# Expert routing, a selective state scan and gated expert matmuls

A Trainium2 kernel in raw Bass, and a series of changes to it. Each change is traced through the code, then its result is given.

The kernel runs four stages, each a block of engine programs ordered against one another by explicit semaphores. `route_stage` normalises tiles of 128 tokens, selects 8 of 32 experts on vector, and lets Pool scatter token entries into `table`. `scan_stage` runs a convolution, projections and a recurrence over chunks of 512 columns, and `plan_stage` turns the expert counts into block starts. `expert_stage` loops over NB blocks: sync streams six weight chunks through three `stage` buffers, scalar and vector split them into `w_hi` and `w_lo`, tensor runs the gate, up and down products, and Pool gathers rows and adds results into `out`. Several semaphores get a head start by `sem_inc`, so that the waits of the first block pass.

## The inputs

The reference program's inputs, by name, type and shape:

~~~text
L0_attn_feat_patch: float32 [2, 4096, 1024]
L0_attn_ln_w: float32 [1024]
L0_attn_ln_b: float32 [1024]
L0_attn_in_proj_W: float32 [96, 1024]
L0_attn_conv_w: float32 [96, 1, 3]
L0_attn_conv_b: float32 [96]
L0_attn_x_proj_W: float32 [38, 96]
L0_attn_dt_proj_W: float32 [96, 6]
L0_attn_dt_proj_b: float32 [96]
L0_attn_A_log: float32 [96, 16]
L0_attn_D_param: float32 [96]
L0_attn_out_proj_W: float32 [1024, 96]
L0_ffn_router_w: float32 [1024, 32]
L0_ffn_router_bias: float32 [32]
L0_ffn_w_gate: float32 [32, 1024, 512]
L0_ffn_w_up: float32 [32, 1024, 512]
L0_ffn_w_down: float32 [32, 512, 1024]
L0_ffn_sw_gate: float32 [1024, 1024]
L0_ffn_sw_up: float32 [1024, 1024]
L0_ffn_sw_down: float32 [1024, 1024]
~~~

## The kernel

This version passes the check below. Parts that the changes do not touch are left out, as marked.

~~~python
import concourse.bass as bass
from concourse import mybir
from contextlib import ExitStack
F32 = mybir.dt.float32
F32R = mybir.dt.float32r
BF16 = mybir.dt.bfloat16
I32 = mybir.dt.int32
U32 = mybir.dt.uint32
ALU = mybir.AluOpType
ACT = mybir.ActivationFunctionType
AX = mybir.AxisListType
P = 128
H = 1024
KH = H // P
E, G, TKG, K = 32, 8, 4, 8
EG = E // G
I = 512
KI = I // P
SH = 2
D, N, R = 96, 16, 6
PG = P // N
NG = D // PG
C = 512
J = C // P
EPS = 1e-5
ROUTED_SCALE = 2.5
NCH = 6
NST = 3
WC = 2048
class Steps:
    def __init__(self, eng, sem, base=0):
        self.eng, self.sem, self.base, self.n = eng, sem, base, 0
    def __call__(self, ins):
        self.n += 1
        ins.then_inc(self.sem, 1)
        self.eng.wait_ge(self.sem, self.base + self.n)
def bc(ap, axis, shape):
    return ap.unsqueeze(axis).to_broadcast(shape)
def route_stage(nc, t_all, batches, io, slots_all):
    (x, xn_d, base_d, out, table, rw, ipw, lnw, lnb, rbias, zT, cnt_base) = io
    T, B = t_all, batches
    TPB = T // B // P
    NT = T // P
    LP = T // B + 2
    FILL = 512
    SLOTS = slots_all
    with ExitStack() as ctx:
        def sb(name, shape, dt=F32):
            return ctx.enter_context(nc.sbuf_tensor(name, shape, dt))
        def pb(name, shape, dt=F32):
            return ctx.enter_context(nc.psum_tensor(name, shape, dt))
        def sem(name):
            return ctx.enter_context(nc.semaphore(name))
# ... lines 54 to 115 left out
        rank = pb("rank", [P, 512])
        zp = pb("zp", [P, 512])
        const_loaded = sem("const_loaded")
        iotas = sem("iotas")
        fills = sem("fills")
        wprep = sem("wprep")
        sums_done = sem("sums_done")
        route_ready = sem("route_ready")
        x_loaded = [sem(f"x_loaded{i}") for i in range(2)]
        xn_ready = sem("xn_ready")
# ... lines 126 to 150 left out
        FILLS = 16 * (E * T // (P * FILL) + SH + 3)
        @block.sync
        def _(sp):
            sp.dma_start(wcat[:, :, 0:E], rw.rearrange("(k p) e -> p k e", p=P)).then_inc(const_loaded, 16)
            sp.dma_start(wraw[:], ipw.rearrange("(k p) d -> p k d", p=P)).then_inc(const_loaded, 16)
            sp.dma_start(lnw_sb[:], lnw).then_inc(const_loaded, 16)
            sp.dma_start(lnb_sb[:], lnb).then_inc(const_loaded, 16)
            sp.dma_start(bias_b[:], rbias.partition_broadcast(P)).then_inc(const_loaded, 16)
            sp.wait_ge(iotas, 4)
            rows = P * FILL
            for c in range(E * T // rows):
                sp.dma_start(table[c * rows:(c + 1) * rows].rearrange("(p f) w -> p f w", p=P),
                             fill[:]).then_inc(fills, 16)
            sp.dma_start(table[(E + SH) * T:SLOTS], fill[0:1]).then_inc(fills, 16)
            for s in range(SH):
                sp.dma_start(table[(E + s) * T:(E + s + 1) * T].rearrange("(p f) w -> p f w", p=P),
                             shared_fill[:]).then_inc(fills, 16)
            sp.dma_start(xn_d[T:T + P], zero_row[:]).then_inc(fills, 16)
            sp.dma_start(out[T:T + P], zero_row[:]).then_inc(fills, 16)
            def load(t, i, s):
                sp.wait_ge(x_free, s)
                sp.dma_start(xt[i][:], x[bass.ds(t * P, P)]).then_inc(x_loaded[i], 16)
            def store(t, i, s):
                sp.wait_ge(xn_ready, s)
                sp.dma_start(xn_d[bass.ds(t * P, P)], xn[i][:]).then_inc(xn_stored[i], 16)
                sp.wait_ge(base_ready, s)
                sp.dma_start(base_d[bass.ds(t * P, P)], bs[i][:]).then_inc(bs_stored[i], 16)
            sp.dma_start(xt[0][:], x[0:P]).then_inc(x_loaded[0], 16)
            sp.dma_start(xt[1][:], x[P:2 * P]).then_inc(x_loaded[1], 16)
            with sp.Fori(0, NT // 2 - 1) as i:
                for q in range(2):
                    store(i * 2 + q, q, i * 2 + q + 1)
                    load(i * 2 + q + 2, q, i * 2 + q + 1)
            for q in range(2):
                store(T // P - 2 + q, q, T // P - 1 + q)
            for q in range(2):
                sp.wait_ge(xn_stored[q], 16 * (NT // 2))
                sp.wait_ge(bs_stored[q], 16 * (NT // 2))
        @block.gpsimd
        def _(pool):
# ... lines 191 to 207 left out
            pool.affine_select(out=ident[:], in_=ident[:], compare_op=ALU.not_equal, fill=1.0, base=0,
                               pattern=[[-1, P]], channel_multiplier=1).then_inc(iotas, 1)
            pool.wait_ge(fills, FILLS)
            def base(t1, i, n):
                pool.wait_ge(xn_ready, t1)
                pool.wait_ge(bs_stored[i], n) if n is not None else None
                pool.tensor_tensor(bs[i][:], xt[i][:], xn[i][:], ALU.add).then_inc(base_ready, 1)
                pool.wait_ge(base_ready, t1)
                pool.sem_inc(x_free, 1)
            def scatter(t1, i):
                pool.wait_ge(payload_ready, t1)
                pool.wait_ge(fills, FILLS)
                for j in range(K):
                    pool.indirect_dma_start(
                        out=table, out_offset=bass.IndirectOffsetOnAxis(ap=slot8[i][:, j:j + 1], axis=0),
                        in_=payload[i][:, j, :], in_offset=None).then_inc(scattered[i], 16)
            def inverse_root(t1, var, rstd_, ready, made):
                pool.wait_ge(ready, t1)
                pool.wait_ge(fills, FILLS)
                pool.tensor_tensor(rstd_[:], var[:, 1:2], minus_half[:], ALU.pow).then_inc(made, 1)
            inverse_root(1, mv[0], rstd[0], var_ready, rstd_ready)
            base(1, 0, None)
            inverse_root(2, mv[1], rstd[1], var_ready, rstd_ready)
            inverse_root(1, mv2[0], rs2[0], var2_ready, rstd2_ready)
            base(2, 1, None)
            with pool.Fori(0, NT // 2 - 1) as i:
                for q in range(2):
# ... lines 235 to 243 left out
        @block.scalar
        def _(act):
            act.sem_inc(tp_free, 2)
            act.sem_inc(zp_free, 1)
            def evacuate(t1, i):
                for h in range(2):
                    act.wait_ge(tp_ready, t1 * 2 - 1 + h)
                    nc.scalar.activation(xnT[i][:, h * 4:h * 4 + 4], tp[h][:], ACT.Copy).then_inc(tp_free, 1)
            def choose(t1, i, b, tb):
                act.wait_ge(lg_ready, t1)
                nc.scalar.activation(score[i][:], lg[i][:, 0:E], ACT.Sigmoid).then_inc(score_ready, 1)
                act.wait_ge(zp_ready, t1)
                nc.scalar.activation(zT[0:D, bass.ds(b * LP + tb * P + 1, P)], zp[0:D, 0:P], ACT.Copy)\
                    .then_inc(zp_free, 1)
            with act.Fori(0, B) as b:
                t0 = b * TPB
                evacuate(t0 + 1, 0)
                with act.Fori(0, TPB // 2 - 1) as i:
                    t = t0 + i * 2
                    evacuate(t + 2, 1)
                    choose(t + 1, 0, b, i * 2)
                    evacuate(t + 3, 0)
                    choose(t + 2, 1, b, i * 2 + 1)
                evacuate(t0 + TPB, 1)
                choose(t0 + TPB - 1, 0, b, TPB - 2)
                choose(t0 + TPB, 1, b, TPB - 1)
        @block.tensor
        def _(pe):
            pe.wait_ge(wprep, 1)
            for k in range(KH):
                nc.tensor.matmul(lg[0][:, 0:D], ones_f[:], wcat[:, k, E:E + D], start=k == 0, stop=k == KH - 1)
            for k in range(KH):
                last = nc.tensor.matmul(lg[1][:, 0:D], ones_f[:], wlnb[:, k], start=k == 0, stop=k == KH - 1)
            last.then_inc(sums_done, 1)
            pe.wait_ge(iotas, 5)
            pe.wait_ge(route_ready, 1)
            def transposes(t1, i):
                pe.wait_ge(xn_ready, t1)
                for h in range(2):
                    pe.wait_ge(tp_free, t1 * 2 - 1 + h)
                    for k in range(4):
                        last = nc.tensor.transpose(tp[h][:, k], xn[i][:, (h * 4 + k) * P:(h * 4 + k + 1) * P],
                                                   ident[:])
                    last.then_inc(tp_ready, 1)
            def project(t1, i):
                pe.wait_ge(tp_free, t1 * 2 + 2)
                pe.wait_ge(lg_free, t1)
                for k in range(KH):
                    last = nc.tensor.matmul(lg[i][:, 0:E + D], xnT[i][:, k], wcat[:, k], start=k == 0,
                                            stop=k == KH - 1)
                last.then_inc(lg_ready, 1)
            def rest(t1, i):
                pe.wait_ge(z_ready, t1)
                pe.wait_ge(zp_free, t1)
                nc.tensor.transpose(zp[0:D, 0:P], z[i][:], ident[:]).then_inc(zp_ready, 1)
                pe.wait_ge(sel_ready, t1)
                pe.wait_ge(rank_free, t1)
                nc.tensor.matmul(rank[:, 0:E], tri[:], sel[i][:], start=True, stop=True)
                nc.tensor.matmul(rank[:, E:2 * E], ones_b[:], sel[i][:], start=True, stop=True)\
                    .then_inc(rank_ready, 1)
            with pe.Fori(0, B) as b:
                t0 = b * TPB
                transposes(t0 + 1, 0)
                project(t0 + 1, 0)
                with pe.Fori(0, TPB // 2 - 1) as i:
                    t = t0 + i * 2
                    transposes(t + 2, 1)
                    project(t + 2, 1)
                    rest(t + 1, 0)
                    transposes(t + 3, 0)
                    project(t + 3, 0)
                    rest(t + 2, 1)
                transposes(t0 + TPB, 1)
                project(t0 + TPB, 1)
                rest(t0 + TPB - 1, 0)
                rest(t0 + TPB, 1)
        @block.vector
        def _(dve):
# ... lines 322 to 334 left out
            dve.wait_ge(sums_done, 1)
            v.tensor_scalar(neg_s[:], lg[0][:, 0:D], -1.0, None, ALU.mult)
            step(v.tensor_copy(c_b[:], lg[1][:, 0:D]))
            dve.sem_inc(route_ready, 1)
            dve.sem_inc(lg_free, 2)
            LN = 4
            RT = 23
            def stats(t, i, n):
                s = Steps(dve, ln_step, t * LN)
                dve.wait_ge(x_loaded[i], n)
                v.bn_stats(st[:, 0], xt[i][:, 0:512])
                s(v.bn_stats(st[:, 1], xt[i][:, 512:1024]))
                s(v.bn_aggr(mv[i][:], st[:].rearrange("p a b -> p (a b)")))
                v.tensor_scalar(mv[i][:, 1:2], mv[i][:, 1:2], EPS, None, ALU.add).then_inc(var_ready, 1)
            def norm(t, i, stored):
                s = Steps(dve, ln_step, t * LN + 2)
                dve.wait_ge(rstd_ready, t + 1)
                if stored is not None:
                    dve.wait_ge(xn_stored[i], stored)
                    dve.wait_ge(base_ready, t - 1)
                v.tensor_scalar(xn[i][:], xt[i][:], mv[i][:, 0:1], rstd[i][:], ALU.subtract, ALU.mult)\
                    .then_inc(xn_ready, 1)
                dve.wait_ge(xn_ready, t + 1)
                v.bn_stats(st2[:, 0], xn[i][:, 0:512])
                s(v.bn_stats(st2[:, 1], xn[i][:, 512:1024]))
                s(v.bn_aggr(mv2[i][:], st2[:].rearrange("p a b -> p (a b)")))
                v.tensor_scalar(mv2[i][:, 1:2], mv2[i][:, 1:2], EPS, None, ALU.add).then_inc(var2_ready, 1)
                assert s.n == LN - 2
            def route(t, i, done):
                s = Steps(dve, rt_step, t * RT)
                dve.wait_ge(score_ready, t + 1)
                dve.wait_ge(rstd2_ready, t + 1)
                s(v.scalar_tensor_tensor(out=zpre[:], in0=neg_s[:], scalar=mv2[i][:, 0:1], in1=lg[i][:, E:E + D],
                                         op0=ALU.mult, op1=ALU.add))
                dve.sem_inc(lg_free, 1)
                v.scalar_tensor_tensor(out=z[i][:], in0=zpre[:], scalar=rs2[i][:], in1=c_b[:],
                                       op0=ALU.mult, op1=ALU.add).then_inc(z_ready, 1)
                s(v.tensor_tensor(biased[:], score[i][:], bias_b[:], ALU.add))
                b4 = biased[:].rearrange("p (g a b) -> p g a b", g=G, b=2)
                v.tensor_tensor(mx[:], b4[:, :, :, 0], b4[:, :, :, 1], ALU.max)
                s(v.tensor_tensor(mn[:], b4[:, :, :, 0], b4[:, :, :, 1], ALU.min))
                v.tensor_tensor(top1[:], mx[:, :, 0], mx[:, :, 1], ALU.max)
                v.tensor_tensor(m2[:], mx[:, :, 0], mx[:, :, 1], ALU.min)
                s(v.tensor_tensor(m3[:], mn[:, :, 0], mn[:, :, 1], ALU.max))
                s(v.tensor_tensor(m2[:], m2[:], m3[:], ALU.max))
                s(v.tensor_tensor(gs[:], top1[:], m2[:], ALU.add))
                dve.wait_ge(route_ready, 1)
                s(v.max(g8[:], gs[:]))
                dve.wait_ge(route_ready, 1)
                s(v.max_index(gi[:], g8[:], gs[:]))
                s(v.tensor_copy(gif[:], gi[:]))
                s(v.tensor_tensor(gcmp[:], bc(iota_e[:, 0:G], 2, [P, G, TKG]),
                                  bc(gif[:, 0:TKG], 1, [P, G, TKG]), ALU.is_equal))
                s(v.tensor_reduce(gmask[:], gcmp[:], AX.X, ALU.add))
                s(v.tensor_tensor(masked[:].rearrange("p (g a) -> p g a", g=G),
                                  biased[:].rearrange("p (g a) -> p g a", g=G),
                                  bc(gmask[:], 2, [P, G, EG]), ALU.mult))
                dve.wait_ge(route_ready, 1)
                s(v.max(v8[:], masked[:]))
                dve.wait_ge(route_ready, 1)
                s(v.max_index(i8[:], v8[:], masked[:]))
                s(v.tensor_copy(i8f[:], i8[:]))
                s(v.tensor_tensor(oh[:], bc(iota_e[:], 1, [P, K, E]), bc(i8f[:], 2, [P, K, E]), ALU.is_equal))
                with nc.allow_low_precision(reason="sums of one-hot rows are 0 or 1"):
                    v.tensor_reduce(sel[i][:], oh[:].rearrange("p k e -> p e k"), AX.X, ALU.add)\
# ... lines 400 to 411 left out
                v.tensor_tensor(cnt_base[:], rank[:, E:2 * E], cnt_base[:], ALU.add)
                v.tensor_scalar(tid[:], tid[:], float(P), None, ALU.add).then_inc(rank_free, 1)
                s(v.tensor_tensor(prod[:], oh[:], bc(slotrow[:], 1, [P, K, E]), ALU.mult))
                s(v.tensor_reduce(slotf[:], prod[:], AX.X, ALU.add))
                dve.wait_ge(rank_free, t + 2)
                v.tensor_copy(slot8[i][:], slotf[:]).then_inc(payload_ready, 1)
                assert s.n == RT, s.n
            stats(0, 0, 16)
# ... lines 420 to 433 left out
def scan_stage(nc, t_all, batches, io):
    (base_d, out, zT, convw, convb, xpT, xpB, xpC, dtT, dtb, alog, dpar, opT) = io
    T, B = t_all, batches
    CPB = T // B // C
    LP = T // B + 2
    with ExitStack() as ctx:
        def sb(name, shape, dt=F32):
            return ctx.enter_context(nc.sbuf_tensor(name, shape, dt))
        def pb(name, shape, dt=F32):
            return ctx.enter_context(nc.psum_tensor(name, shape, dt))
        def sem(name):
            return ctx.enter_context(nc.semaphore(name))
# ... lines 446 to 481 left out
        yp = pb("yp", [P, 512])
        op = [pb(f"op{i}", [P, 512]) for i in range(2)]
        loaded = sem("loaded")
        consts = sem("consts")
        a_ready = sem("a_ready")
        conv_ready = sem("conv_ready")
        u_ready = sem("u_ready")
# ... lines 489 to 511 left out
        def _(sp):
            for dst, src in ((cw, convw), (cb, convb), (w_dt, xpT), (w_B, xpB), (w_C, xpC), (w_dtp, dtT),
                             (b_dt, dtb), (a_log, alog), (dp, dpar), (w_o, opT)):
                sp.dma_start(dst[:], src).then_inc(loaded, 16)
            with sp.Fori(0, chunks) as c:
                for j in range(J):
                    sp.dma_start(bs[j][:], base_d[bass.ds(c * C + j * P, P)]).then_inc(base_in[j], 16)
                for j in range(J):
                    sp.wait_ge(op_free, c * (2 * J) + 2 * j + 4)
                    sp.dma_start(out[bass.ds(c * C + j * P, P)], bs[j][:]).then_inc(base_out, 16)
                sp.wait_ge(base_out, c * (16 * J) + 16 * J)
        @block.gpsimd
        def _(pool):
            g = nc.gpsimd
            g.memset(spread[:], 1.0)
            g.memset(gather[:], 1.0).then_inc(consts, 1)
            pool.wait_ge(consts, 1)
            g.affine_select(out=spread[:], in_=spread[:], compare_op=ALU.is_ge, fill=0.0, base=0,
                            pattern=[[P, NG], [1, P]], channel_multiplier=-N)
            g.affine_select(out=gather[:], in_=gather[:], compare_op=ALU.is_ge, fill=0.0, base=0,
                            pattern=[[P, NG], [-N, D]], channel_multiplier=1).then_inc(consts, 1)
            pool.wait_ge(consts, 2)
            g.affine_select(out=spread[:], in_=spread[:], compare_op=ALU.is_ge, fill=0.0, base=N - 1,
                            pattern=[[-P, NG], [-1, P]], channel_multiplier=N)
            g.affine_select(out=gather[:], in_=gather[:], compare_op=ALU.is_ge, fill=0.0, base=N - 1,
                            pattern=[[-P, NG], [N, D]], channel_multiplier=-1).then_inc(consts, 1)
            pool.wait_ge(consts, 3)
            pool.sem_inc(hc_ready, 0 + 2)
            with pool.Fori(0, chunks) as c:
                for q in range(NG):
                    pool.wait_ge(scan_done, c * NG + q + 1)
                    pool.wait_ge(y_acc, c * NG + q + 1)
                    g.tensor_tensor(hc[q % 2][:], hs[q % 2][:], Cs[:], ALU.mult).then_inc(hc_ready, 1)
        @block.scalar
        def _(act):
            a = nc.scalar
            act.wait_ge(loaded, 160)
            a.activation(a_neg[:], a_log[:], ACT.Exp).then_inc(a_ready, 1)
            act.wait_ge(a_ready, 2)
            with act.Fori(0, chunks) as c:
                act.wait_ge(conv_ready, c + 1)
                a.activation(u[:], conv[:], ACT.Silu, bias=cb[:]).then_inc(u_ready, 1)
                act.wait_ge(proj_ready, c * 2 + 1)
                a.activation(dr[:], proj[0:R], ACT.Copy)
                a.activation(Bs[:], op[0][:], ACT.Copy)
                a.activation(Cs[:], op[1][:], ACT.Copy).then_inc(bc_ready, 1)
                act.wait_ge(pre_ready, c + 1)
                a.activation(ab[:], pre[:], ACT.Abs).then_inc(act_sp, 1)
                act.wait_ge(act_sp, c * 3 + 1)
                a.activation(ex[:], ab[:], ACT.Exp, scale=-1.0).then_inc(act_sp, 1)
                act.wait_ge(act_sp, c * 3 + 2)
                a.activation(ln[:], ex[:], ACT.Ln, bias=1.0).then_inc(act_sp, 1)
                for q in range(NG):
                    act.wait_ge(rep_ready, c * NG + q + 1)
                    act.wait_ge(dA_free, c * NG + q + 1)
                    a.activation(dA[q % 2][:], rep_d[q % 2][:], ACT.Exp, scale=a_neg[:, q:q + 1])\
                        .then_inc(dA_ready, 1)
        @block.tensor
        def _(pe):
            m = nc.tensor.matmul
            pe.wait_ge(loaded, 160)
            pe.wait_ge(consts, 3)
            pe.sem_inc(y_acc, 2)
            with pe.Fori(0, chunks) as c:
                pe.wait_ge(u_ready, c + 1)
                pe.wait_ge(op_free, c * (2 * J) + 2)
                m(proj[0:R], w_dt[:], u[:], start=True, stop=True)
                m(op[0][:], w_B[:], u[:], start=True, stop=True)
                m(op[1][:], w_C[:], u[:], start=True, stop=True).then_inc(proj_ready, 1)
                pe.wait_ge(bc_ready, c + 1)
                m(proj[0:D], w_dtp[:], dr[:], start=True, stop=True).then_inc(proj_ready, 1)
                pe.wait_ge(delta_ready, c + 1)
                def spread_to(q):
                    pe.wait_ge(dA_ready, c * NG + q + 1)
                    pe.wait_ge(dBu_ready, c * NG + q + 1)
                    m(rep_d[q % 2][:], spread[:, q], delta[:], start=True, stop=True)
                    m(rep_u[q % 2][:], spread[:, q], du[:], start=True, stop=True).then_inc(rep_ready, 1)
                spread_to(0)
                spread_to(1)
                for q in range(NG):
                    pe.wait_ge(hc_ready, c * NG + q + 3)
                    m(yp[0:D], gather[:, q], hc[q % 2][:], start=q == 0, stop=q == NG - 1).then_inc(y_acc, 1)
                    if q + 2 < NG:
                        spread_to(q + 2)
                pe.wait_ge(y_ready, c + 1)
                for j in range(J):
                    for h in range(2):
                        pe.wait_ge(op_free, c * (2 * J) + 2 * j + h + 1)
                        m(op[h][:], yT[:, j * P:(j + 1) * P], w_o[:, h * 512:(h + 1) * 512], start=True,
                          stop=True).then_inc(op_ready, 1)
        @block.vector
        def _(dve):
            v = nc.vector
            dve.wait_ge(a_ready, 1)
            v.tensor_scalar(a_neg[:], a_neg[:], -1.0, None, ALU.mult).then_inc(a_ready, 1)
            dve.wait_ge(loaded, 160)
            dve.sem_inc(dBu_ready, 2)
            dve.sem_inc(dA_ready, 2)
            dve.sem_inc(op_free, 2)
            dve.sem_inc(dA_free, 2)
            ST = 12
            with dve.Fori(0, B) as b:
                v.memset(state[:], 0.0).then_inc(state_set, 1)
                dve.wait_ge(state_set, b + 1)
                with dve.Fori(0, CPB) as cc:
                    c = b * CPB + cc
                    col = b * LP + cc * C
                    s = Steps(dve, dve_step, c * ST)
                    s(v.tensor_scalar(conv[:], zT[0:D, bass.ds(col, C)], cw[:, 0:1], None, ALU.mult))
                    s(v.scalar_tensor_tensor(out=conv[:], in0=zT[0:D, bass.ds(col + 1, C)], scalar=cw[:, 1:2],
                                             in1=conv[:], op0=ALU.mult, op1=ALU.add))
                    v.scalar_tensor_tensor(out=conv[:], in0=zT[0:D, bass.ds(col + 2, C)], scalar=cw[:, 2:3],
                                           in1=conv[:], op0=ALU.mult, op1=ALU.add).then_inc(conv_ready, 1)
                    dve.wait_ge(proj_ready, c * 2 + 2)
                    v.tensor_scalar(pre[:], proj[0:D], b_dt[:], None, ALU.add).then_inc(pre_ready, 1)
                    dve.wait_ge(act_sp, c * 3 + 2)
                    v.tensor_scalar(small[:], ex[:], 2.0 ** -5, None, ALU.is_lt)
# ... lines 629 to 665 left out
def plan_stage(nc, t_all, cnt_base, starts, experts):
    T = t_all
    NSH = SH * T // C
    NR = T * K // C + E - 1
    PAD = (E + SH) * T
    with ExitStack() as ctx:
        def sb(name, shape, dt=F32):
            return ctx.enter_context(nc.sbuf_tensor(name, shape, dt))
# ... lines 674 to 687 left out
        made = ctx.enter_context(nc.semaphore("made"))
        done = ctx.enter_context(nc.semaphore("done"))
        block = ctx.enter_context(nc.Block())
        @block.gpsimd
        def _(pool):
            g = nc.gpsimd
            g.iota(reg_i[:], pattern=[[T, E]], base=0, channel_multiplier=0)
            g.iota(blk_i[:], pattern=[[1, NR]], base=0, channel_multiplier=0)
            g.iota(starts[:, 0:NSH], pattern=[[C, NSH]], base=E * T, channel_multiplier=0)
            g.iota(starts[:, NSH + NR:NSH + NR + 1], pattern=[[0, 1]], base=PAD, channel_multiplier=0)
            g.iota(experts[:, NSH + NR:NSH + NR + 1], pattern=[[0, 1]], base=E - 1, channel_multiplier=0)
            g.iota(experts[:, 0:NSH].rearrange("p (a b) -> p a b", a=SH), pattern=[[1, SH], [0, T // C]],
                   base=E, channel_multiplier=0).then_inc(made, 1)
        @block.vector
        def _(dve):
            v = nc.vector
            s = Steps(dve, done)
            dve.wait_ge(made, 1)
            v.memset(one[:], 1.0)
            v.tensor_copy(reg_f[:], reg_i[:])
            s(v.tensor_copy(blk[:], blk_i[:]))
            s(v.tensor_tensor(cnt[:], cnt_base[0:1], reg_f[:], ALU.subtract))
            s(v.tensor_scalar(cnt_int[:], cnt[:], float(C - 1), None, ALU.add))
            s(v.tensor_scalar(cnt_int[:], cnt_int[:], C.bit_length() - 1, None, ALU.logical_shift_right))
            s(v.tensor_copy(nblk[:], cnt_int[:]))
            s(v.tensor_tensor_scan(cum[:], one[:], nblk[:], 0.0, ALU.mult, ALU.add))
            s(v.tensor_tensor(before[:], bc(blk[:], 2, [1, NR, E]), bc(cum[:], 1, [1, NR, E]), ALU.is_ge))
            s(v.tensor_reduce(eid[:], before[:], AX.X, ALU.add))
            s(v.tensor_tensor(before[:], before[:], bc(nblk[:], 1, [1, NR, E]), ALU.mult))
            s(v.tensor_reduce(first[:], before[:], AX.X, ALU.add))
            s(v.tensor_tensor(first[:], blk[:], first[:], ALU.subtract))
            v.tensor_scalar(idle[:], eid[:], float(E), None, ALU.is_ge)
            s(v.tensor_scalar(start[:], eid[:], float(T), None, ALU.mult))
            s(v.scalar_tensor_tensor(out=start[:], in0=first[:], scalar=float(C), in1=start[:], op0=ALU.mult,
                                     op1=ALU.add))
            s(v.tensor_scalar(first[:], start[:], -1.0, float(PAD), ALU.mult, ALU.add))
            s(v.tensor_tensor(first[:], first[:], idle[:], ALU.mult))
            s(v.tensor_tensor(starts[:, NSH:NSH + NR], start[:], first[:], ALU.add))
            s(v.tensor_scalar(experts[:, NSH:NSH + NR], eid[:], float(E - 1), None, ALU.min))
def expert_stage(nc, t_all, io):
    (xn_d, out, table, w_all, starts, experts) = io
    T = t_all
    NB = SH * T // C + T * K // C + E - 1
    with ExitStack() as ctx:
        def sb(name, shape, dt=F32):
            return ctx.enter_context(nc.sbuf_tensor(name, shape, dt))
        def pb(name, shape, dt=F32):
            return ctx.enter_context(nc.psum_tensor(name, shape, dt))
        def sem(name):
            return ctx.enter_context(nc.semaphore(name))
# ... lines 738 to 753 left out
        tp = [pb(f"tx{i}", [P, J, P]) for i in range(2)]
        pd = [pb(f"pd{i}", [P, 512]) for i in range(2)]
        made = sem("ident_made")
        staged = [sem(f"staged{i}") for i in range(NST)]
        split_hi = sem("split_hi")
        split = sem("split")
        idx_loaded = sem("idx_loaded")
        idx_copied = sem("idx_copied")
        gathered = sem("gathered")
        tp_ready = sem("tx_ready")
# ... lines 764 to 767 left out
        up_read = sem("up_read")
        ah_ready = sem("ah_ready")
        a_ready = sem("act_ready")
        a_used = sem("a_used")
        down_ready = sem("down_ready")
        down_read = sem("down_read")
        added = sem("added")
        y_free = sem("y_free")
        block = ctx.enter_context(nc.Block())
        @block.sync
        def _(sp):
            def load(b, q, s):
                e = sp.value_load(experts[0:1, bass.ds(b, 1)], min_val=0, max_val=E + SH - 1) if q in (0, 4) else load.e
                load.e = e
                sp.wait_ge(split, s)
                sp.dma_start(stage[q % NST][:], w_all[bass.ds(e * NCH + q, 1)]
                             .rearrange("a p c -> (a p) c")).then_inc(staged[q % NST], 16)
            for q in range(4):
                load(0, q, q + 1)
            with sp.Fori(0, NB) as b:
                for n, q in enumerate((4, 5)):
                    load(b, q, b * NCH + 4 + n + 1)
                for q in range(4):
                    load(b + 1, q, b * NCH + 6 + q + 1)
        @block.gpsimd
        def _(pool):
            g = nc.gpsimd
            g.memset(ident[:], 0.0).then_inc(made, 1)
            pool.wait_ge(made, 1)
            g.affine_select(out=ident[:], in_=ident[:], compare_op=ALU.not_equal, fill=1.0, base=0,
                            pattern=[[-1, P]], channel_multiplier=1).then_inc(made, 1)
            pool.sem_inc(y_free, J)
            def gather(b, n):
                first = pool.value_load(starts[0:1, bass.ds(b, 1)], min_val=0, max_val=(E + SH) * T)
                g.dma_start(idx_in[:], table[bass.ds(first, C)].rearrange("(p j) w -> p j w", p=P))\
                    .then_inc(idx_loaded, 16)
                pool.wait_ge(idx_loaded, n * 16)
                pool.wait_ge(made, 2)
                for j in range(J):
                    g.indirect_dma_start(out=xraw[:, j], out_offset=None, in_=xn_d,
                                         in_offset=bass.IndirectOffsetOnAxis(ap=idx_in[:, j, 0:1], axis=0))\
                        .then_inc(gathered, 16)
            gather(0, 1)
            with pool.Fori(0, NB) as b:
                pool.wait_ge(idx_copied, b + 1)
                pool.wait_ge(tp_ready, b * KH + KH)
                gather(b + 1, b + 2)
                for j in range(J):
                    pool.wait_ge(down_read, b * (2 * J) + 2 * j + 4)
                    pool.wait_ge(made, 2)
                    g.indirect_dma_start(out=out, out_offset=bass.IndirectOffsetOnAxis(ap=idx_cur[:, j, 0:1], axis=0),
                                         in_=y[:, j], in_offset=None, compute_op=ALU.add).then_inc(added, 16)
                    pool.wait_ge(added, b * (16 * J) + 16 * j + 16)
                    pool.sem_inc(y_free, 1)
            pool.wait_ge(added, 16 * J * NB)
            pool.wait_ge(gathered, 16 * J * (NB + 1))
        @block.scalar
        def _(act):
            a = nc.scalar
            act.sem_inc(gate_read, 2)
            def high(q, n):
                act.wait_ge(staged[q % NST], n)
                a.activation(w_hi[q][:], stage[q % NST][:], ACT.Copy).then_inc(split_hi, 1)
            def x_high(k, n):
                act.wait_ge(tp_ready, n + k + 1)
                a.activation(x_hi[:, k], tp[k % 2][:].rearrange("p j c -> p (j c)"), ACT.Copy)\
                    .then_inc(xh_ready, 1)
            for q in range(4):
                high(q, 16 * (q // NST + 1))
            for k in range(KH):
                x_high(k, 0)
            with act.Fori(0, NB) as b:
                act.wait_ge(down_ready, b * KH + KH)
                for q in (4, 5):
                    high(q, b * 32 + 32)
                for i in range(KI):
                    act.wait_ge(gu_ready, b * KI + i + 1)
                    act.wait_ge(up_read, b * KI + i + 1)
                    a.activation(sg[:], pg[i % 2][:], ACT.Silu).then_inc(gate_read, 1)
                    act.wait_ge(up_read, b * KI + i + 2)
                    a.activation(a_hi[:, i], av[:], ACT.Copy).then_inc(ah_ready, 1)
                    high(i, b * 32 + 32 + 16 * (i // NST + 1))
                for k in range(KH):
                    x_high(k, b * KH + KH)
        @block.vector
        def _(dve):
            v = nc.vector
            dve.sem_inc(up_read, 1)
            dve.sem_inc(split, NST)
            dve.sem_inc(down_read, 2)
            dve.sem_inc(a_ready, 1)
            def low(q, s):
                dve.wait_ge(split_hi, s)
                v.tensor_tensor(w_lo[q][:], stage[q % NST][:], w_hi[q][:], ALU.subtract).then_inc(split, 1)
            def x_low(k, n):
                dve.wait_ge(xh_ready, n + k + 1)
                v.tensor_tensor(x_lo[:, k], tp[k % 2][:].rearrange("p j c -> p (j c)"), x_hi[:, k], ALU.subtract)\
                    .then_inc(xT_ready, 1)
            for q in range(4):
                low(q, q + 1)
            for k in range(KH):
                x_low(k, 0)
            with dve.Fori(0, NB) as b:
                dve.wait_ge(idx_loaded, b * 16 + 16)
                dve.wait_ge(y_free, b * J + J)
                v.tensor_copy(idx_cur[:], idx_in[:]).then_inc(idx_copied, 1)
                dve.wait_ge(idx_copied, b + 1)
                for q in (4, 5):
                    low(q, b * NCH + q + 1)
                for i in range(KI):
                    dve.wait_ge(gate_read, b * KI + i + 3)
                    dve.wait_ge(a_ready, b * KI + i + 1)
                    v.tensor_tensor(av[:], pu[i % 2][:], sg[:], ALU.mult).then_inc(up_read, 1)
                    dve.wait_ge(ah_ready, b * KI + i + 1)
                    v.tensor_tensor(a_lo[:, i], av[:], a_hi[:, i], ALU.subtract).then_inc(a_ready, 1)
                    low(i, b * NCH + NCH + i + 1)
                for k in range(KH):
                    x_low(k, b * KH + KH)
                    j, h = k // 2, k % 2
                    dve.wait_ge(down_ready, b * KH + KH + k + 1)
                    v.tensor_scalar(y[:, j, h * 512:(h + 1) * 512], pd[k % 2][:],
                                    idx_cur[:, j, 1:2].bitcast(F32), None, ALU.mult).then_inc(down_read, 1)
        @block.tensor
        def _(pe):
            m = nc.tensor.matmul
            pe.sem_inc(down_ready, KH)
            pe.wait_ge(made, 2)
            def transposes(k, n):
                pe.wait_ge(xT_ready, n + k - 1) if not (isinstance(n, int) and n + k < 2) else None
                for j in range(J):
                    last = nc.tensor.transpose(tp[k % 2][:, j], xraw[:, j, k * P:(k + 1) * P], ident[:])
                last.then_inc(tp_ready, 1)
            def product(dst, w, cols, x, xs, first, last):
                hi, lo = w
                m(dst, hi[:, cols], x[0][xs], start=first, stop=False)
                m(dst, hi[:, cols], x[1][xs], start=False, stop=False)
                return m(dst, lo[:, cols], x[0][xs], start=False, stop=last)
            pe.wait_ge(gathered, 16 * J)
            for k in range(KH):
                transposes(k, 0)
            with pe.Fori(0, NB) as b:
                pe.wait_ge(xT_ready, b * KH + KH)
                for i in range(KI):
                    pe.wait_ge(split, b * NCH + i + 1 + NST)
                    pe.wait_ge(gate_read, b * KI + i + 1)
                    pe.wait_ge(up_read, b * KI + i) if i >= 1 else pe.wait_ge(gate_read, b * KI + 1)
                    for half, dst in ((0, pg[i % 2]), (1, pu[i % 2])):
                        for k in range(KH):
                            c0 = half * 1024 + k * P
                            last = product(dst[:], (w_hi[i], w_lo[i]), slice(c0, c0 + P), (x_hi, x_lo),
                                           (slice(None), k), k == 0, k == KH - 1)
                    last.then_inc(gu_ready, 1)
                def down(k, ks):
                    j, h = k // 2, k % 2
                    for i in ks:
                        for part, (wa, wb) in enumerate(((a_hi, w_hi), (a_hi, w_lo), (a_lo, w_hi))):
                            last = m(pd[k % 2][:], wa[:, i, j * P:(j + 1) * P], wb[4 + h][:, i * 512:(i + 1) * 512],
                                     start=i == 0 and part == 0, stop=i == KI - 1 and part == 2)
                    return last
                pe.wait_ge(gathered, b * (16 * J) + 32 * J)
                pe.wait_ge(split, b * NCH + NCH + NST)
                for k in range(KH):
                    if k != 1:
                        transposes(k, b * KH + KH)
                    if k == 0:
                        transposes(1, b * KH + KH)
                        pe.wait_ge(down_read, b * KH + 1)
                        pe.wait_ge(a_ready, b * KI + KI)
                        down(0, range(KI - 1))
                        pe.wait_ge(down_read, b * KH + 2)
                        down(1, range(KI - 1))
                        pe.wait_ge(a_ready, b * KI + KI + 1)
                        down(0, (KI - 1,)).then_inc(down_ready, 1)
                    elif k == 1:
                        down(1, (KI - 1,)).then_inc(down_ready, 1)
                    else:
                        pe.wait_ge(down_read, b * KH + k + 1)
                        down(k, range(KI)).then_inc(down_ready, 1)
def build(nc, A, T, B):
    slots = (E + SH) * T + C
    NB = SH * T // C + T * K // C + E - 1
    xn_d = nc.dram_tensor("xn_rows", [T + P, H], F32, kind="Internal").ap()
    base_d = nc.dram_tensor("base_rows", [T, H], F32, kind="Internal").ap()
    table = nc.dram_tensor("slot_table", [slots, 2], I32, kind="Internal").ap()
    with ExitStack() as ctx:
        starts = ctx.enter_context(nc.sbuf_tensor("starts", [1, NB + 1], I32))
        experts = ctx.enter_context(nc.sbuf_tensor("experts", [1, NB + 1], I32))
        with ExitStack() as part:
            cnt_base = part.enter_context(nc.sbuf_tensor("cnt_base", [P, E], F32))
            zT = part.enter_context(nc.sbuf_tensor("zT", [P, B * (T // B + 2)], F32))
            route_stage(nc, T, B, (A["x"], xn_d, base_d, A["out"], table, A["rw"], A["ipw"], A["lnw"], A["lnb"],
                                   A["rbias"], zT, cnt_base), slots)
            scan_stage(nc, T, B, (base_d, A["out"], zT, A["convw"], A["convb"], A["xpT"], A["xpB"], A["xpC"],
                                  A["dtT"], A["dtb"], A["alog"], A["dpar"], A["opT"]))
            plan_stage(nc, T, cnt_base, starts, experts)
        expert_stage(nc, T, (xn_d, A["out"], table, A["w_all"], starts, experts))
def layouts(x, ln_w, ln_b, in_proj_W, conv_w, conv_b, x_proj_W, dt_proj_W, dt_proj_b, A_log, D_param, out_proj_W,
            router_w, router_bias, w_gate, w_up, w_down, sw_gate, sw_up, sw_down):
    import numpy as np
    def halves(w):
        return w.reshape(H, SH, I).transpose(1, 0, 2)
# ... lines 969 to 974 left out
    T = x.shape[0] * x.shape[1]
    return {
        "x": x.reshape(T, H), "rw": router_w, "ipw": in_proj_W.T, "lnw": ln_w.reshape(KH, P).T,
        "lnb": ln_b.reshape(KH, P).T, "rbias": router_bias, "convw": conv_w.reshape(D, 3),
        "convb": conv_b.reshape(D, 1), "xpT": x_proj_W[:R].T, "xpB": np.tile(x_proj_W[R:R + N].T, (1, PG)),
        "xpC": np.tile(x_proj_W[R + N:].T, (1, PG)), "dtT": dt_proj_W.T, "dtb": dt_proj_b.reshape(D, 1),
# ... lines 981 to 983 left out
def kernel(**inputs):
# ... lines 985 to 991 left out
    B, L = names["x"].shape[:2]
    T = B * L
    nc = bacc.Bacc("TRN2", target_bir_lowering=False, num_devices=1)
    A = {k: nc.dram_tensor(f"in_{k}", v.shape, _mybir.dt.from_np(v.dtype), kind="ExternalInput").ap()
         for k, v in arrays.items()}
    A["out"] = nc.dram_tensor("out_rows", [T + P, H], F32, kind="ExternalOutput").ap()
# ... lines 998 to 1001 left out
~~~

## The check

Each version is built for the chip and then run in the instruction-level simulator with its race detector on. The run must end, and the outputs must be finite and agree with the reference within bounds. A version can fail by a data race (a PSUM bank conflict among them), a semaphore race, a deadlock, NaN or inf, wrong values, a read of memory that it has not written, or a refusal by the build. The simulator fills memory that was never written with NaN and refuses most reads of bytes that still belong to an earlier tile.

## Change 1, to the kernel above

This one passes the check and is taken as given; a later change starts from it.

~~~diff
--- before.py
+++ after.py
@@ -27,13 +27,19 @@
 NCH = 6
 NST = 3
 WC = 2048
+def wait_apart(eng, passed, sem, value):
+    eng.wait_ge(sem, value)
+    eng.sem_inc(passed, 1)
 class Steps:
-    def __init__(self, eng, sem, base=0):
-        self.eng, self.sem, self.base, self.n = eng, sem, base, 0
-    def __call__(self, ins):
+    def __init__(self, eng, sem, base=0, passed=None):
+        self.eng, self.sem, self.base, self.passed, self.n = eng, sem, base, passed, 0
+    def __call__(self, ins, apart=False):
         self.n += 1
         ins.then_inc(self.sem, 1)
-        self.eng.wait_ge(self.sem, self.base + self.n)
+        if apart:
+            wait_apart(self.eng, self.passed, self.sem, self.base + self.n)
+        else:
+            self.eng.wait_ge(self.sem, self.base + self.n)
 def bc(ap, axis, shape):
     return ap.unsqueeze(axis).to_broadcast(shape)
 def route_stage(nc, t_all, batches, io, slots_all):
~~~

## Change 2, to the kernel above

~~~diff
--- before.py
+++ after.py
@@ -757,6 +757,7 @@
         staged = [sem(f"staged{i}") for i in range(NST)]
         split_hi = sem("split_hi")
         split = sem("split")
+        w_used = sem("w_used")
         idx_loaded = sem("idx_loaded")
         idx_copied = sem("idx_copied")
         gathered = sem("gathered")
@@ -825,33 +826,34 @@
         def _(act):
             a = nc.scalar
             act.sem_inc(gate_read, 2)
-            def high(q, n):
+            def high(q, s, n):
                 act.wait_ge(staged[q % NST], n)
+                act.wait_ge(w_used, s)
                 a.activation(w_hi[q][:], stage[q % NST][:], ACT.Copy).then_inc(split_hi, 1)
             def x_high(k, n):
                 act.wait_ge(tp_ready, n + k + 1)
                 a.activation(x_hi[:, k], tp[k % 2][:].rearrange("p j c -> p (j c)"), ACT.Copy)\
                     .then_inc(xh_ready, 1)
             for q in range(4):
-                high(q, 16 * (q // NST + 1))
+                high(q, q + 1, 16 * (q // NST + 1))
             for k in range(KH):
                 x_high(k, 0)
             with act.Fori(0, NB) as b:
-                act.wait_ge(down_ready, b * KH + KH)
                 for q in (4, 5):
-                    high(q, b * 32 + 32)
+                    high(q, b * NCH + q + 1, b * 32 + 32)
                 for i in range(KI):
                     act.wait_ge(gu_ready, b * KI + i + 1)
                     act.wait_ge(up_read, b * KI + i + 1)
                     a.activation(sg[:], pg[i % 2][:], ACT.Silu).then_inc(gate_read, 1)
                     act.wait_ge(up_read, b * KI + i + 2)
                     a.activation(a_hi[:, i], av[:], ACT.Copy).then_inc(ah_ready, 1)
-                    high(i, b * 32 + 32 + 16 * (i // NST + 1))
+                    high(i, b * NCH + NCH + i + 1, b * 32 + 32 + 16 * (i // NST + 1))
                 for k in range(KH):
                     x_high(k, b * KH + KH)
         @block.vector
         def _(dve):
             v = nc.vector
+            dve.sem_inc(w_used, NCH)
             dve.sem_inc(up_read, 1)
             dve.sem_inc(split, NST)
             dve.sem_inc(down_read, 2)
@@ -884,13 +886,12 @@
                 for k in range(KH):
                     x_low(k, b * KH + KH)
                     j, h = k // 2, k % 2
-                    dve.wait_ge(down_ready, b * KH + KH + k + 1)
+                    dve.wait_ge(down_ready, b * KH + k + 1)
                     v.tensor_scalar(y[:, j, h * 512:(h + 1) * 512], pd[k % 2][:],
                                     idx_cur[:, j, 1:2].bitcast(F32), None, ALU.mult).then_inc(down_read, 1)
         @block.tensor
         def _(pe):
             m = nc.tensor.matmul
-            pe.sem_inc(down_ready, KH)
             pe.wait_ge(made, 2)
             def transposes(k, n):
                 pe.wait_ge(xT_ready, n + k - 1) if not (isinstance(n, int) and n + k < 2) else None
@@ -917,6 +918,7 @@
                             last = product(dst[:], (w_hi[i], w_lo[i]), slice(c0, c0 + P), (x_hi, x_lo),
                                            (slice(None), k), k == 0, k == KH - 1)
                     last.then_inc(gu_ready, 1)
+                    pe.sem_inc(w_used, 1)
                 def down(k, ks):
                     j, h = k // 2, k % 2
                     for i in ks:
@@ -943,6 +945,7 @@
                     else:
                         pe.wait_ge(down_read, b * KH + k + 1)
                         down(k, range(KI)).then_inc(down_ready, 1)
+                pe.sem_inc(w_used, 2)
 def build(nc, A, T, B):
     slots = (E + SH) * T + C
     NB = SH * T // C + T * K // C + E - 1
~~~

The change guards the scalar writes of w_hi with a new semaphore w_used in place of the down_ready wait, and removes the KH head start of down_ready. Two things are to be checked: whether vector's down_ready counts match the increments left in tensor, and whether w_used reaches high's value only after tensor's reads of w_hi[q] have finished.

Tensor raises `down_ready` once per k: on `down(0, (KI - 1,))`, on `down(1, (KI - 1,))` and on `down(k, range(KI))` for k = 2 to 7. That is 8 = KH per block, each on a matmul. Vector now waits for `b * KH + k + 1` with no head start, and scalar no longer waits on it. The counts match.

In block 1, `high(5, ...)` wants `w_used` at 6 + 5 + 1 = 12. Vector gives 6, block 0's four `pe.sem_inc(w_used, 1)` make 10, and `pe.sem_inc(w_used, 2)` makes 12. Just ahead of that line stands `down(7, ...)` with h = 1, whose 12 matmuls read `w_hi[5]` eight times.

A `sem_inc` runs on the sequencer, and the Trainium skill's page on PSUM says that such an instruction waits for earlier ones to be dispatched, not to complete. Scalar's last wait on finished tensor work is `tp_ready` at 16 in `x_high(7, ...)`. Those transposes follow `down(6, ...)`, so `w_hi[4]` is safe, but they precede `down(7, ...)`. Scalar overwrites `w_hi[5]` with no order against its reads, which is a data race.

Verdict: it fails with a data race.

Result: the version failed with a data race.

~~~text
RaceCondition: Single-core race (core 0)
WRITE(w_hi5) without proper synchronization with prior op READ(w_hi5) which is PE instruction #2343, but this WRITE is only synchronized with PE instructions through #2340.
Prior Instruction I-3109 :  PE Matmult out=[dt.float32@pd1_set:[[512, 128], [1, 512]]] in=[dt.float32r@w_hi5_set:[[2048, 128], [1, 512]], dt.float32r@a_lo_set+384:[[2048, 128], [1, 128]]] start_tensor_calc=False stop_tensor_calc=False tile_size=(128, 128) tile_position=(0, 0) 
Current Instruction I-2390 : ACT Activation wait:S[w_used]>=R[Activation_tmp_2387] out=[dt.float32r@w_hi5_set:[[2048, 128], [1, 2048]]] in=[dt.float32@stage2_set:[[2048, 128], [1, 2048]], 0, 1, 0] func=ActivationFunctionType.Copy  update:S[split_hi]++1
~~~

## Change 3, on top of change 1

~~~diff
--- before.py
+++ after.py
@@ -122,6 +122,8 @@
         rank = pb("rank", [P, 512])
         zp = pb("zp", [P, 512])
         const_loaded = sem("const_loaded")
+        dve_passed = sem("dve_passed")
+        pool_passed = sem("pool_passed")
         iotas = sem("iotas")
         fills = sem("fills")
         wprep = sem("wprep")
@@ -221,8 +223,7 @@
                 pool.wait_ge(base_ready, t1)
                 pool.sem_inc(x_free, 1)
             def scatter(t1, i):
-                pool.wait_ge(payload_ready, t1)
-                pool.wait_ge(fills, FILLS)
+                wait_apart(pool, pool_passed, payload_ready, t1)
                 for j in range(K):
                     pool.indirect_dma_start(
                         out=table, out_offset=bass.IndirectOffsetOnAxis(ap=slot8[i][:, j:j + 1], axis=0),
@@ -367,7 +368,7 @@
                 v.tensor_scalar(mv2[i][:, 1:2], mv2[i][:, 1:2], EPS, None, ALU.add).then_inc(var2_ready, 1)
                 assert s.n == LN - 2
             def route(t, i, done):
-                s = Steps(dve, rt_step, t * RT)
+                s = Steps(dve, rt_step, t * RT, dve_passed)
                 dve.wait_ge(score_ready, t + 1)
                 dve.wait_ge(rstd2_ready, t + 1)
                 s(v.scalar_tensor_tensor(out=zpre[:], in0=neg_s[:], scalar=mv2[i][:, 0:1], in1=lg[i][:, E:E + D],
@@ -383,10 +384,8 @@
                 v.tensor_tensor(m2[:], mx[:, :, 0], mx[:, :, 1], ALU.min)
                 s(v.tensor_tensor(m3[:], mn[:, :, 0], mn[:, :, 1], ALU.max))
                 s(v.tensor_tensor(m2[:], m2[:], m3[:], ALU.max))
-                s(v.tensor_tensor(gs[:], top1[:], m2[:], ALU.add))
-                dve.wait_ge(route_ready, 1)
-                s(v.max(g8[:], gs[:]))
-                dve.wait_ge(route_ready, 1)
+                s(v.tensor_tensor(gs[:], top1[:], m2[:], ALU.add), apart=True)
+                s(v.max(g8[:], gs[:]), apart=True)
                 s(v.max_index(gi[:], g8[:], gs[:]))
                 s(v.tensor_copy(gif[:], gi[:]))
                 s(v.tensor_tensor(gcmp[:], bc(iota_e[:, 0:G], 2, [P, G, TKG]),
@@ -394,10 +393,8 @@
                 s(v.tensor_reduce(gmask[:], gcmp[:], AX.X, ALU.add))
                 s(v.tensor_tensor(masked[:].rearrange("p (g a) -> p g a", g=G),
                                   biased[:].rearrange("p (g a) -> p g a", g=G),
-                                  bc(gmask[:], 2, [P, G, EG]), ALU.mult))
-                dve.wait_ge(route_ready, 1)
-                s(v.max(v8[:], masked[:]))
-                dve.wait_ge(route_ready, 1)
+                                  bc(gmask[:], 2, [P, G, EG]), ALU.mult), apart=True)
+                s(v.max(v8[:], masked[:]), apart=True)
                 s(v.max_index(i8[:], v8[:], masked[:]))
                 s(v.tensor_copy(i8f[:], i8[:]))
                 s(v.tensor_tensor(oh[:], bc(iota_e[:], 1, [P, K, E]), bc(i8f[:], 2, [P, K, E]), ALU.is_equal))
@@ -488,6 +485,8 @@
         yp = pb("yp", [P, 512])
         op = [pb(f"op{i}", [P, 512]) for i in range(2)]
         loaded = sem("loaded")
+        dve_passed = sem("dve_passed")
+        sp_passed = sem("sp_passed")
         consts = sem("consts")
         a_ready = sem("a_ready")
         conv_ready = sem("conv_ready")
@@ -525,7 +524,7 @@
                 for j in range(J):
                     sp.wait_ge(op_free, c * (2 * J) + 2 * j + 4)
                     sp.dma_start(out[bass.ds(c * C + j * P, P)], bs[j][:]).then_inc(base_out, 16)
-                sp.wait_ge(base_out, c * (16 * J) + 16 * J)
+                wait_apart(sp, sp_passed, base_out, c * (16 * J) + 16 * J)
         @block.gpsimd
         def _(pool):
             g = nc.gpsimd
@@ -618,7 +617,7 @@
             ST = 12
             with dve.Fori(0, B) as b:
                 v.memset(state[:], 0.0).then_inc(state_set, 1)
-                dve.wait_ge(state_set, b + 1)
+                wait_apart(dve, dve_passed, state_set, b + 1)
                 with dve.Fori(0, CPB) as cc:
                     c = b * CPB + cc
                     col = b * LP + cc * C
@@ -760,6 +759,7 @@
         tp = [pb(f"tx{i}", [P, J, P]) for i in range(2)]
         pd = [pb(f"pd{i}", [P, 512]) for i in range(2)]
         made = sem("ident_made")
+        pool_passed = sem("pool_passed")
         staged = [sem(f"staged{i}") for i in range(NST)]
         split_hi = sem("split_hi")
         split = sem("split")
@@ -807,8 +807,7 @@
                 first = pool.value_load(starts[0:1, bass.ds(b, 1)], min_val=0, max_val=(E + SH) * T)
                 g.dma_start(idx_in[:], table[bass.ds(first, C)].rearrange("(p j) w -> p j w", p=P))\
                     .then_inc(idx_loaded, 16)
-                pool.wait_ge(idx_loaded, n * 16)
-                pool.wait_ge(made, 2)
+                wait_apart(pool, pool_passed, idx_loaded, n * 16)
                 for j in range(J):
                     g.indirect_dma_start(out=xraw[:, j], out_offset=None, in_=xn_d,
                                          in_offset=bass.IndirectOffsetOnAxis(ap=idx_in[:, j, 0:1], axis=0))\
@@ -819,8 +818,7 @@
                 pool.wait_ge(tp_ready, b * KH + KH)
                 gather(b + 1, b + 2)
                 for j in range(J):
-                    pool.wait_ge(down_read, b * (2 * J) + 2 * j + 4)
-                    pool.wait_ge(made, 2)
+                    wait_apart(pool, pool_passed, down_read, b * (2 * J) + 2 * j + 4)
                     g.indirect_dma_start(out=out, out_offset=bass.IndirectOffsetOnAxis(ap=idx_cur[:, j, 0:1], axis=0),
                                          in_=y[:, j], in_offset=None, compute_op=ALU.add).then_inc(added, 16)
                     pool.wait_ge(added, b * (16 * J) + 16 * j + 16)
~~~

The change uses wait_apart with dve_passed, pool_passed and sp_passed at selected waits, replacing the already-met second waits where those stood. Two things are to be checked: whether every scatter into table still follows all the writes counted by fills, and whether each wait_apart holds back the max, max_index or indirect DMA after it until its data has landed.

Sync adds 16 to `fills` for each of `E * T // rows` DMAs, for each of SH shared fills, and for three more: the table tail, `xn_d[T:T + P]` and `out[T:T + P]`. The sum is `FILLS`. Pool still executes `pool.wait_ge(fills, FILLS)` right after the `affine_select` of `ident`, and every `scatter` comes later in that stream. The removed wait asked for a value already reached, so the order stays.

`wait_apart` emits the `wait_ge` first, so each value still stands ahead of its consumer. In `route` the steps on `gs`, `g8`, `masked` and `v8` still count in `rt_step` up to RT = 23. The dropped `route_ready` waits asked for the 1 that vector itself had added earlier.

On Pool, `payload_ready` keeps t1, `idx_loaded` at `n * 16` is the full count of the n-th load, and `down_read` less its head start of 2 is 8b + 2j + 2, both halves of `y[:, j]`. `made` guarded `ident`, which tensor reads behind its own wait. Nobody waits on a `passed` semaphore, so none can block.

Verdict: it passes the check.

Result: the version passed the check.

## Change 4, to the kernel above

~~~diff
--- before.py
+++ after.py
@@ -757,6 +757,7 @@
         staged = [sem(f"staged{i}") for i in range(NST)]
         split_hi = sem("split_hi")
         split = sem("split")
+        w_used = sem("w_used")
         idx_loaded = sem("idx_loaded")
         idx_copied = sem("idx_copied")
         gathered = sem("gathered")
@@ -825,33 +826,34 @@
         def _(act):
             a = nc.scalar
             act.sem_inc(gate_read, 2)
-            def high(q, n):
+            def high(q, s, n):
                 act.wait_ge(staged[q % NST], n)
+                act.wait_ge(w_used, s)
                 a.activation(w_hi[q][:], stage[q % NST][:], ACT.Copy).then_inc(split_hi, 1)
             def x_high(k, n):
                 act.wait_ge(tp_ready, n + k + 1)
                 a.activation(x_hi[:, k], tp[k % 2][:].rearrange("p j c -> p (j c)"), ACT.Copy)\
                     .then_inc(xh_ready, 1)
             for q in range(4):
-                high(q, 16 * (q // NST + 1))
+                high(q, q + 1, 16 * (q // NST + 1))
             for k in range(KH):
                 x_high(k, 0)
             with act.Fori(0, NB) as b:
-                act.wait_ge(down_ready, b * KH + KH)
                 for q in (4, 5):
-                    high(q, b * 32 + 32)
+                    high(q, b * NCH + q + 1, b * 32 + 32)
                 for i in range(KI):
                     act.wait_ge(gu_ready, b * KI + i + 1)
                     act.wait_ge(up_read, b * KI + i + 1)
                     a.activation(sg[:], pg[i % 2][:], ACT.Silu).then_inc(gate_read, 1)
                     act.wait_ge(up_read, b * KI + i + 2)
                     a.activation(a_hi[:, i], av[:], ACT.Copy).then_inc(ah_ready, 1)
-                    high(i, b * 32 + 32 + 16 * (i // NST + 1))
+                    high(i, b * NCH + NCH + i + 1, b * 32 + 32 + 16 * (i // NST + 1))
                 for k in range(KH):
                     x_high(k, b * KH + KH)
         @block.vector
         def _(dve):
             v = nc.vector
+            dve.sem_inc(w_used, NCH)
             dve.sem_inc(up_read, 1)
             dve.sem_inc(split, NST)
             dve.sem_inc(down_read, 2)
@@ -917,6 +919,7 @@
                             last = product(dst[:], (w_hi[i], w_lo[i]), slice(c0, c0 + P), (x_hi, x_lo),
                                            (slice(None), k), k == 0, k == KH - 1)
                     last.then_inc(gu_ready, 1)
+                    pe.sem_inc(w_used, 1)
                 def down(k, ks):
                     j, h = k // 2, k % 2
                     for i in ks:
@@ -943,6 +946,7 @@
                     else:
                         pe.wait_ge(down_read, b * KH + k + 1)
                         down(k, range(KI)).then_inc(down_ready, 1)
+                pe.sem_inc(w_used, 2)
 def build(nc, A, T, B):
     slots = (E + SH) * T + C
     NB = SH * T // C + T * K // C + E - 1
~~~

The change guards the scalar writes of w_hi with a new semaphore w_used in place of the down_ready wait, and leaves the head start of down_ready. Two things are to be checked: whether w_used reaches high's value only after tensor's reads of w_hi[q] have finished, and whether a_hi is rewritten only after the previous block's down has read it.

In block 1, `high(5, ...)` waits for `w_used` at `b * NCH + q + 1` = 12. Vector gives 6, four `pe.sem_inc(w_used, 1)` give 4, and `pe.sem_inc(w_used, 2)` at the end of block 0 gives the last 2. The matmuls ahead of that line are `down(7, range(KI))`: h = 1, so they read `w_hi[5]`.

The Trainium skill's page on PSUM states that a semaphore instruction on the sequencer waits only until earlier instructions are dispatched, and that an increment marks completion when it sits on the matmul. The 12 can therefore be reached with `down(7, ...)` still reading. The latest finished tensor work that scalar has waited for is `tp_ready` at 16, set by the transposes issued before `down(7, ...)`. The Copy into `w_hi[5]` races with those reads. The head start of `down_ready` plays no part, since scalar no longer waits on it.

`a_hi[:, i]` is rewritten after `gu_ready` reaches `b * KI + i + 1`. That increment sits on a matmul behind all of the previous block's `down`, and matmuls complete in program order. This place holds, and the race on `w_hi[5]` remains.

Verdict: it fails with a data race.

Result: the version failed with a data race.

~~~text
RaceCondition: Single-core race (core 0)
WRITE(w_hi5) without proper synchronization with prior op READ(w_hi5) which is PE instruction #2343, but this WRITE is only synchronized with PE instructions through #2340.
Prior Instruction I-3094 :  PE Matmult out=[dt.float32@pd1_set:[[512, 128], [1, 512]]] in=[dt.float32r@w_hi5_set:[[2048, 128], [1, 512]], dt.float32r@a_lo_set+384:[[2048, 128], [1, 128]]] start_tensor_calc=False stop_tensor_calc=False tile_size=(128, 128) tile_position=(0, 0) 
Current Instruction I-2390 : ACT Activation wait:S[w_used]>=R[Activation_tmp_2387] out=[dt.float32r@w_hi5_set:[[2048, 128], [1, 2048]]] in=[dt.float32@stage2_set:[[2048, 128], [1, 2048]], 0, 1, 0] func=ActivationFunctionType.Copy  update:S[split_hi]++1
~~~

## Change 5, on top of change 3

~~~diff
--- before.py
+++ after.py
@@ -230,7 +230,6 @@
                         in_=payload[i][:, j, :], in_offset=None).then_inc(scattered[i], 16)
             def inverse_root(t1, var, rstd_, ready, made):
                 pool.wait_ge(ready, t1)
-                pool.wait_ge(fills, FILLS)
                 pool.tensor_tensor(rstd_[:], var[:, 1:2], minus_half[:], ALU.pow).then_inc(made, 1)
             inverse_root(1, mv[0], rstd[0], var_ready, rstd_ready)
             base(1, 0, None)
@@ -347,14 +346,14 @@
             LN = 4
             RT = 23
             def stats(t, i, n):
-                s = Steps(dve, ln_step, t * LN)
+                s = Steps(dve, ln_step, t * LN, dve_passed)
                 dve.wait_ge(x_loaded[i], n)
                 v.bn_stats(st[:, 0], xt[i][:, 0:512])
-                s(v.bn_stats(st[:, 1], xt[i][:, 512:1024]))
+                s(v.bn_stats(st[:, 1], xt[i][:, 512:1024]), apart=True)
                 s(v.bn_aggr(mv[i][:], st[:].rearrange("p a b -> p (a b)")))
                 v.tensor_scalar(mv[i][:, 1:2], mv[i][:, 1:2], EPS, None, ALU.add).then_inc(var_ready, 1)
             def norm(t, i, stored):
-                s = Steps(dve, ln_step, t * LN + 2)
+                s = Steps(dve, ln_step, t * LN + 2, dve_passed)
                 dve.wait_ge(rstd_ready, t + 1)
                 if stored is not None:
                     dve.wait_ge(xn_stored[i], stored)
@@ -363,7 +362,7 @@
                     .then_inc(xn_ready, 1)
                 dve.wait_ge(xn_ready, t + 1)
                 v.bn_stats(st2[:, 0], xn[i][:, 0:512])
-                s(v.bn_stats(st2[:, 1], xn[i][:, 512:1024]))
+                s(v.bn_stats(st2[:, 1], xn[i][:, 512:1024]), apart=True)
                 s(v.bn_aggr(mv2[i][:], st2[:].rearrange("p a b -> p (a b)")))
                 v.tensor_scalar(mv2[i][:, 1:2], mv2[i][:, 1:2], EPS, None, ALU.add).then_inc(var2_ready, 1)
                 assert s.n == LN - 2
@@ -485,8 +484,6 @@
         yp = pb("yp", [P, 512])
         op = [pb(f"op{i}", [P, 512]) for i in range(2)]
         loaded = sem("loaded")
-        dve_passed = sem("dve_passed")
-        sp_passed = sem("sp_passed")
         consts = sem("consts")
         a_ready = sem("a_ready")
         conv_ready = sem("conv_ready")
@@ -524,7 +521,7 @@
                 for j in range(J):
                     sp.wait_ge(op_free, c * (2 * J) + 2 * j + 4)
                     sp.dma_start(out[bass.ds(c * C + j * P, P)], bs[j][:]).then_inc(base_out, 16)
-                wait_apart(sp, sp_passed, base_out, c * (16 * J) + 16 * J)
+                sp.wait_ge(base_out, c * (16 * J) + 16 * J)
         @block.gpsimd
         def _(pool):
             g = nc.gpsimd
@@ -617,7 +614,7 @@
             ST = 12
             with dve.Fori(0, B) as b:
                 v.memset(state[:], 0.0).then_inc(state_set, 1)
-                wait_apart(dve, dve_passed, state_set, b + 1)
+                dve.wait_ge(state_set, b + 1)
                 with dve.Fori(0, CPB) as cc:
                     c = b * CPB + cc
                     col = b * LP + cc * C
~~~

The change removes the fills wait from inverse_root, makes the bn_stats waits in stats and norm apart, and returns two scan_stage waits to plain wait_ge. Two things are to be checked: whether bn_aggr reads st and st2 only after both bn_stats writes have landed, and whether the remaining fills wait orders every scatter after the initial writes of table.

`stats` writes `st[:, 0]`, then `st[:, 1]`. The second `bn_stats` adds 1 to `ln_step`, and `wait_apart` waits for `t * LN + 1` before it raises `dve_passed`; `bn_aggr` comes after both. `norm` does the same for `st2` with base `t * LN + 2`. Both `Steps` now receive route_stage's `dve_passed`, and each still counts two steps, so `assert s.n == LN - 2` holds. The second half is covered by the semaphore. The first is covered by the same wait: its `bn_stats` stands ahead of the one that carries the increment, and the Trainium skill's page on PSUM calls the VectorE queue strict FIFO.

Pool's `pool.wait_ge(fills, FILLS)` stays ahead of the first `inverse_root` call, and `FILLS` is 16 for every DMA counted in `fills`. All scatters follow it in Pool's stream. `inverse_root` touches only `rstd_`, `var` and `minus_half`, none of them a target of those DMAs.

In `scan_stage`, `base_out` at `c * (16 * J) + 16 * J` is the full count of four stores per chunk, and `state_set` at `b + 1` is one memset per batch. The plain waits keep both values.

Verdict: it passes the check.

Result: the version passed the check.
